# A change to a kernel

A Trainium2 kernel in Tile. Each change is traced through the code before it is run; then its result is given, and at the end why.

## The inputs

From the reference program:

~~~python
kernel_name = 'mk_seq_preln_d2_jaxref_r8_d6b3ec'
~~~

The reference program's inputs, by name, type and shape:

~~~text
L0_attn_x: float32 [2, 1024, 128]
L0_attn_Wq: float32 [16, 64, 128]
L0_attn_bq: float32 [16, 64]
L0_attn_Wk: float32 [16, 64, 128]
L0_attn_bk: float32 [16, 64]
L0_attn_Wv: float32 [16, 64, 128]
L0_attn_bv: float32 [16, 64]
L0_attn_proj: float32 [1024, 128]
L0_ffn_W: float32 [128, 128]
L0_ffn_Wp: float32 [32, 128]
L0_ffn_bp: float32 [32]
L0_ffn_sim: float32 [32, 4]
L0_ffn_temp: float32 [1]
L0_ffn_Wd0: float32 [1, 128]
L0_ffn_Wu0: float32 [128, 1]
L0_ffn_Wd1: float32 [2, 128]
L0_ffn_Wu1: float32 [128, 2]
L0_ffn_Wd2: float32 [4, 128]
L0_ffn_Wu2: float32 [128, 4]
L0_ffn_Wd3: float32 [8, 128]
L0_ffn_Wu3: float32 [128, 8]
L1_attn_W_k: float32 [128, 128]
L1_attn_W_v: float32 [128, 128]
L1_attn_W_o: float32 [128, 128]
L1_ffn_Wr1: float32 [128, 32]
L1_ffn_br1: float32 [32]
L1_ffn_Wr2: float32 [32, 8]
L1_ffn_br2: float32 [8]
L1_ffn_Ws1: float32 [128, 512]
L1_ffn_bs1: float32 [512]
L1_ffn_Ws2: float32 [512, 128]
L1_ffn_bs2: float32 [128]
L1_ffn_We1: float32 [8, 128, 512]
L1_ffn_be1: float32 [8, 512]
L1_ffn_We2: float32 [8, 512, 128]
L1_ffn_be2: float32 [8, 128]
~~~

## The kernel

This version passes the check below. Parts that the changes do not touch are left out, as marked.

~~~python
import math
from contextlib import ExitStack, contextmanager
import concourse.bass as bass
import concourse.tile as tile
from concourse import mybir
from concourse.masks import make_identity
from concourse._compat import with_exitstack
FP = mybir.dt.float32
AF = mybir.ActivationFunctionType
ALU = mybir.AluOpType
AX = mybir.AxisListType
P = 128
EPS = 1e-5
NEG = -1e30
@with_exitstack
def two_layers(ctx: ExitStack, tc: tile.TileContext, a: dict, out: bass.AP):
    nc = tc.nc
    V, S, G, T = nc.vector, nc.scalar, nc.gpsimd, nc.tensor
    B, SEQ, D = a["L0_attn_x"].shape
    H, DH, _ = a["L0_attn_Wq"].shape
    NC = H * DH // P
    NB = SEQ // P
    NT = B * NB
    TOK = B * SEQ
    NG = TOK // 512
    ranks = [a[f"L0_ffn_Wd{i}"].shape[0] for i in range(4)]
    roff = [sum(ranks[:i]) for i in range(4)]
    NR = sum(ranks)
    NP = a["L0_ffn_Wp"].shape[0]
    H1, DK = 16, 8
    NE, _, I = a["L1_ffn_We1"].shape
    NF = I // P
    NH = a["L1_ffn_Wr1"].shape[1]
    const = ctx.enter_context(tc.tile_pool(name="const", bufs=1))
    xnp = ctx.enter_context(tc.tile_pool(name="xnp", bufs=2))
    work = ctx.enter_context(tc.tile_pool(name="work", bufs=3))
    small = ctx.enter_context(tc.tile_pool(name="small", bufs=4))
    banks = {}
    @contextmanager
    def dealt(waits="pool", **tags):
        assert sum(n * size for n, size in tags.values()) == 8
        with tc.tile_pool(name="ps", bufs=1, space=bass.MemoryType.PSUM, reuse_waits=waits) as pool:
            banks.update(pool=pool, tags=tags)
            yield
    def bank(tag):
        n, size = banks["tags"][tag]
        return banks["pool"].tile([P, size, 512], FP, tag=tag, name=f"{tag}p", bufs=n)
    def big():
        return bank("big")
    def tr():
        return bank("tr").rearrange("p o (j q) -> p (o j) q", q=P)
    def acc():
        return bank("acc").rearrange("p o (j q) -> p (o j) q", q=P)
    def mm(o, lhsT, rhs, start=True, stop=True):
        T.matmul(o, lhsT=lhsT, rhs=rhs, start=start, stop=stop)
    def bcast(ap, axis, shape):
        return ap.unsqueeze(axis).to_broadcast(list(shape))
    x = const.tile([P, NT, D], FP, name="x")
# ... lines 59 to 62 left out
    ident = const.tile([P, P], FP, name="ident")
    make_identity(nc, ident)
    NS = (2 * SEQ + NE * (P - 1)) // P
    dram = ctx.enter_context(tc.tile_pool(name="dram", bufs=1, space=bass.MemoryType.DRAM))
    rows = [dram.tile([SEQ, D], FP, name=f"rows{b}") for b in range(B)]
    given = [dram.tile([NS * P, D], FP, name=f"given{b}") for b in range(B)]
    def rsqrt_parts(y, v, least, op):
        c = small.tile(list(v.shape), FP, tag="rsq", name="rsq")
        def bound():
            V.tensor_scalar(c, v, least, None, op)
        def guess():
            S.activation(y, c, AF.Ln)
            S.activation(y, y, AF.Exp, scale=-0.5)
        def refine():
            V.tensor_tensor(c, c, y, ALU.mult)
            V.tensor_tensor(c, c, y, ALU.mult)
            V.tensor_scalar(c, c, -0.5, 1.5, ALU.mult, ALU.add)
            V.tensor_tensor(y, y, c, ALU.mult)
        return bound, guess, refine
    def rsqrt(*of):
        for part in rsqrt_parts(*of):
            part()
    def layernorm_T():
        xnT = xnp.tile([P, TOK], FP, tag="xnT", name="xnT")
        for g in range(NG):
            mv = small.tile([P, 4, 2], FP, tag="mv", name="mv")
            for j in range(4):
                st = small.tile([P, V.BN_STATS_DIM], FP, tag="st", name="st")
                V.bn_stats(st, x[:, 4 * g + j, :])
                V.bn_aggr(mv[:, j, :], st)
            rstd = small.tile([P, 4], FP, tag="rstd", name="rstd")
            rsqrt(rstd, mv[:, :, 1], EPS, ALU.add)
            t = tr()
            for j in range(4):
                xn = work.tile([P, D], FP, tag="xn", name="xn")
# ... lines 98 to 104 left out
    def transposed(dst, src):
        n, m = src.shape
        t = tr()
        T.transpose(t[:m, 0, :n], src, ident[:n, :n])
        V.tensor_copy(dst, t[:m, 0, :n])
    wkT = const.tile([P, D], FP, name="wkT")
    m2 = const.tile([P, D], FP, name="m2")
    iota = const.tile([P, 1, NE], FP, name="iota")
    for e in range(NE):
        G.memset(iota[:, :, e : e + 1], float(NE - e))
    wr1 = const.tile([P, NH], FP, name="wr1")
    br1 = const.tile([NH, 1], FP, name="br1")
    wr2 = const.tile([NH, NE], FP, name="wr2")
    br2 = const.tile([P, 1, NE], FP, name="br2")
    be1 = const.tile([P, (NE + 1) * NF], FP, name="be1")
    be2 = const.tile([NE + 1, D], FP, name="be2")
    NQ = H1 // 4
    side_of = const.tile([P, 4], FP, name="side_of")
    pre = ExitStack()
    pp0 = pre.enter_context(tc.tile_pool(name="pre", bufs=1, side="right"))
    own = [pp0.tile([P, NB, H1, 32], FP, name="own0")]
    lT, rT = [[pp0.tile([P, SEQ], FP, name=f"{k}T0{g}") for g in range(2)] for k in "lr"]
    lT, rT = [lT], [rT]
    flat = lambda side, part: side.rearrange("p n h k -> p (n h) k")[:, :, part]
    def fill(side, eng):
        eng.memset(flat(side, slice(DK + 2, 32)), 0.0)
        eng.memset(flat(side, slice(DK + 2, DK + 3)), 1.0)
    def prepare(b, c, one, on, scratch):
        n = b * NB + 4 * c
        L = own[b][:, 4 * c : 4 * c + 4]
        w = {}
        def rows():
            qp = one()
            for j in range(4):
                mm(qp[:, j, :], xn2T[:, bass.ts(n + j, P)], wkT)
            q3 = qp.rearrange("p j (h k) -> p (j h) k", k=DK)
            (S.copy if on is S else V.tensor_copy)(flat(L, slice(0, DK)), q3)
            w["sq"] = scratch()
            G.tensor_tensor(w["sq"], flat(L, slice(0, DK)), flat(L, slice(0, DK)), ALU.mult)
        def squares():
            nsq = small.tile([P, 4 * H1], FP, tag="nsq", name="nsq", bufs=1)
            V.tensor_reduce(nsq, w["sq"], AX.X, ALU.add, negate=True)
            V.tensor_copy(flat(L, slice(DK, DK + 2)), bcast(nsq, 2, [P, 4 * H1, 2]))
        def turn(g, one=one, on=on):
            t = one()
            for j in range(4):
                T.transpose(t[:, j, :], L[:, j, 4 * g : 4 * g + 4, :].rearrange("p h k -> p (h k)"), ident)
            t = t.rearrange("p j q -> p (j q)")
            for k, dst in enumerate((lT[b][g], rT[b][g])):
                dst = dst[:, c * 512 : (c + 1) * 512]
                by, plus = side_of[:, 2 * k : 2 * k + 1], side_of[:, 2 * k + 1 : 2 * k + 2]
                if on is S:
                    S.activation(dst, t, AF.Identity, bias=plus, scale=by)
                else:
                    V.tensor_scalar(dst, t, by, plus, ALU.mult, ALU.add)
        return rows, squares, lambda *of: lambda: turn(*of)
    mid = ctx.enter_context(ExitStack())
    side = mid.enter_context(tc.tile_pool(name="side", bufs=1))
    W = NR + 4 + NP
    wall = side.tile([P, D + W], FP, name="wall")
    brow = side.tile([P, 1, W], FP, name="brow")
    wu = side.tile([P, 2, D], FP, name="wu")
    G.memset(wu, 0.0)
    downs = [side.tile([P, P], FP, name=f"down{i}") for i in range(2)]
# ... lines 169 to 171 left out
    with ExitStack() as l0:
        wp = l0.enter_context(tc.tile_pool(name="l0w", bufs=1))
        wqkvT = wp.tile([P, 3, H * DH], FP, name="wqkvT")
        RH = SEQ // H
        M2 = H // 2
        assert 2 * DH == P and 2 * RH == P and NC == NB and NB == 8
        proj = wp.tile([P, M2, D], FP, name="proj")
        bz = wp.tile([P, H], FP, name="bz")
        bqk = wp.tile([P, 2 * NC], FP, name="bqk")
        mask = wp.tile([P, SEQ], FP, name="mask")
# ... lines 182 to 188 left out
        qkv = l0.enter_context(tc.tile_pool(name="qkv", bufs=3))
        zp = l0.enter_context(tc.tile_pool(name="zp", bufs=3))
        early = l0.enter_context(ExitStack())
        early.enter_context(dealt(big=(2, 2), tr=(2, 1), acc=(2, 1)))
        stage = early.enter_context(tc.tile_pool(name="stage", bufs=1))
        nat = []
        for i, k in enumerate("qkv"):
            w = stage.tile([P, NC, D], FP, name=f"nat_{k}")
# ... lines 197 to 201 left out
        bnat = stage.tile([2 * NC, P], FP, name="bnat")
        for i, k in enumerate("qk"):
            nc.gpsimd.dma_start(
                bnat[i * NC : (i + 1) * NC, :],
                a[f"L0_attn_b{k}"].rearrange("(c two) d -> c (two d)", two=2),
            )
        vnat = stage.tile([H, 2, DH], FP, name="vnat")
# ... lines 209 to 216 left out
        for k, src in names.items():
            raw[k] = stage.tile(list(src.shape), FP, name=f"raw_{k}")
            nc.gpsimd.dma_start(raw[k], src)
        raw["wd"] = stage.tile([NR, D], FP, name="raw_wd")
        raw["wu"] = stage.tile([P, P], FP, name="raw_wu")
# ... lines 222 to 229 left out
        simI = stage.tile([NP, 4 + NP], FP, name="simI")
        nc.gpsimd.dma_start(simI[:, :4], a["L0_ffn_sim"])
        bp = stage.tile([NP, 1], FP, name="bp")
        nc.gpsimd.dma_start(bp, a["L0_ffn_bp"].unsqueeze(1))
        temp = stage.tile([P, 1], FP, name="temp")
# ... lines 235 to 239 left out
        raw["be1"] = stage.tile([(NE + 1) * NF, P], FP, name="raw_be1")
# ... lines 241 to 245 left out
        xn2T = xnp.tile([P, TOK], FP, tag="xnT", name="xn2T")
        for i in range(3):
            for c0 in range(0, NC, 4):
                t = tr()
                for c in range(4):
# ... lines 251 to 253 left out
        def sides_of_rows():
            row = stage.tile([P, 4, 4, 32], FP, name="row")
            G.memset(row, 0.0)
            for k, part, value in (
                (0, slice(0, DK), 1.0), (0, slice(DK + 1, DK + 2), 1.0), (1, slice(DK, DK + 1), 1.0),
                (2, slice(0, DK), 2.0), (2, slice(DK, DK + 1), 1.0), (3, slice(DK + 1, DK + 2), 1.0),
            ):
                G.memset(row[:, k, :, part], value)
            row = row.rearrange("p k h j -> p k (h j)")
            G.tensor_tensor(row, row, bcast(ident, 1, [P, 4, P]), ALU.mult)
            V.tensor_reduce(side_of, row, AX.X, ALU.add)
        def small_weights():
# ... lines 266 to 276 left out
            sq = stage.tile([NP, 4], FP, name="simsq")
            V.tensor_tensor(sq, sim, sim, ALU.mult)
            ones = stage.tile([NP, P], FP, name="ones")
# ... lines 280 to 282 left out
            colscale = stage.tile([P, 4], FP, name="colscale")
            rsqrt(colscale, t[:, 0, :4], 1e-24, ALU.max)
            V.tensor_scalar(temp, temp, float(math.log(1.0 / 0.01)), None, ALU.min)
            S.activation(temp, temp, AF.Exp)
            V.tensor_scalar(colscale, colscale, temp, None, ALU.mult)
            t = tr()
            mm(t[:, 0, :4], raw["wp"], sim)
            V.tensor_tensor(wall[:, sc : sc + 4], t[:, 0, :4], colscale, ALU.mult)
            V.tensor_copy(simI[:, 4:], ident[:NP, :NP])
            V.tensor_scalar(ones, ones, bp, None, ALU.mult)
            t = tr()
            mm(t[:, 0, : 4 + NP], ones, simI)
# ... lines 295 to 297 left out
            wvT = stage.tile([P, D], FP, name="wvT")
            woT = stage.tile([P, D], FP, name="woT")
            transposed(wvT, raw["wv"])
            transposed(woT, raw["wo"])
            bd = stage.tile([P, D], FP, name="bd")
            t = tr()
            mm(t[:, 0, :], wvT, wkT)
            V.tensor_scalar(bd, t[:, 0, :], 1.0 / math.sqrt(DK), None, ALU.mult)
            bd3 = bd.rearrange("p (h k) -> p h k", k=DK)
            G.affine_select(
# ... lines 308 to 317 left out
        SC = 1.0 / math.sqrt(DH)
        def project(unit):
            b, c = divmod(unit["n"], NC)
            q = unit["q"] = qkv.tile([P, NB, 2, DH], FP, tag="q", name="q")
            k = unit["k"] = qkv.tile([P, SEQ], FP, tag="k", name="k")
            v = unit["v"] = qkv.tile([P, NB, P], FP, tag="v", name="v", bufs=4)
            cols = bass.ts(c, P)
            def heads(which, xs):
                t = acc().rearrange("p j q -> p (j q)")
                for hh in range(2):
                    hs = slice(hh * DH, (hh + 1) * DH)
                    mm(t[hs, :], wqkvT[:, which, c * P + hh * DH : c * P + (hh + 1) * DH], xs)
                return t
            def do_q(j, xs):
                t = heads(0, xs)
                S.activation(
                    q[:, 4 * j : 4 * j + 4].rearrange("p i r u -> p i u r"),
                    t.rearrange("p (i u r) -> p i u r", r=2, u=DH),
                    AF.Identity, bias=bqk[:, c : c + 1], scale=-SC,
                )
            def do_k(j, xs):
                t = heads(1, xs)
                V.tensor_scalar(k[:, bass.ts(j, 512)], t, bqk[:, NC + c : NC + c + 1], None, ALU.add)
            def do_v(j, xs):
                t = acc()
                for i in range(4):
                    for half in range(2):
                        hs = slice(half * DH, (half + 1) * DH)
                        mm(t[hs, i, :], xs[:, i * P + half * DH : i * P + (half + 1) * DH], wqkvT[:, 2, cols])
                S.copy(v[:, 4 * j : 4 * j + 4, :], t)
            out = []
            for f in (do_q, do_k, do_v):
                for j in range(SEQ // 512):
                    xs = xnT[:, b * SEQ + j * 512 : b * SEQ + (j + 1) * 512]
                    out.append(lambda f=f, j=j, xs=xs: f(j, xs))
            return out
        def scores(it):
            i, unit = it["i"], it["unit"]
            n = (i + 1) * P
            it["sc"] = [bank("sc").rearrange("p c q -> p (c q)")[:, :n] for hh in range(2)]
            for o in range(0, n, 512):
                w = min(512, n - o)
                for hh in range(2):
                    hs = slice(hh * DH, (hh + 1) * DH)
                    mm(
                        it["sc"][hh][:, o : o + w],
                        unit["q"][hs, i].rearrange("p r u -> p (r u)"), unit["k"][hs, o : o + w],
                    )
        def weigh(it):
            n = (it["i"] + 1) * P
            it["sum"] = small.tile([P, 2], FP, tag="sums", name="sums")
            it["p"] = []
            for hh in range(2):
                nmax = small.tile([P, 1], FP, tag="nmax", name="nmax")
                p = pp.tile([P, SEQ], FP, tag=f"p{hh}", name=f"p{hh}")
                V.tensor_tensor_reduce(
                    out=p[:, :n], in0=it["sc"][hh], in1=mask[:, SEQ - n :],
                    scale=1.0, scalar=-NEG, op0=ALU.add, op1=ALU.min, accum_out=nmax,
                )
                S.activation(
                    p[:, :n], p[:, :n], AF.Exp, bias=nmax, scale=-1.0,
                    accum_out=it["sum"][:, hh : hh + 1],
                )
                it["p"].append(p)
        def divide(it):
            n = (it["i"] + 1) * P
            r = small.tile([P, 2], FP, tag="rz", name="rz")
            V.reciprocal(r, it["sum"])
            for hh in range(2):
                p = it["p"][hh]
                G.tensor_scalar(p[:, :n], p[:, :n], r[:, hh : hh + 1], SC, ALU.mult, ALU.mult)
        def flip(it, *heads):
            i, g = it["i"], it["i"] // 2
            group = it["group"]
            for hh in heads:
                if i % 2 == 0:
                    group["pT", hh] = tp.tile(
                        [P, 2 * g + 2, 2, 2, DH], FP, tag=f"pT{g}{hh}", name=f"pT{g}{hh}"
                    )
            t = bank("flip").rearrange("p r (j u) -> p r j u", u=DH)
            for k, hh in enumerate(heads):
                it["t", hh] = t[:, :, 4 * k : 4 * k + i + 1, :]
                for j in range(i + 1):
                    for r in range(2):
                        rs = slice(r * DH, (r + 1) * DH)
                        T.transpose(it["t", hh][:, r, j, :], it["p"][hh][rs, bass.ts(j, P)], ident[rs, rs])
        def keep(it, hh):
            i = it["i"]
            copy = (V.tensor_copy, S.copy)[hh]
            copy(
                it["group"]["pT", hh][:, : i + 1, i % 2].rearrange("p j r u -> p r j u"), it["t", hh]
            )
        def attend(group):
            g, unit = group["g"], group["unit"]
            v = unit["v"]
            z = zs[:, 256 * (g // 2) : 256 * (g // 2) + 256]
            def head(hh):
                for j in range(2 * g + 2):
                    i0 = max(0, j - 2 * g)
                    for r in range(2):
                        mm(
                            z[r * DH : (r + 1) * DH, hh * P + i0 * DH : (hh + 1) * P],
                            v[:, j, hh * DH : (hh + 1) * DH],
                            group["pT", hh][:, j, i0:, r, :],
                            start=j == 0, stop=j == 2 * g + 1,
                        )
            def leave():
                zT, c = unit["zT"], unit["n"] % NC
                V.tensor_tensor(
                    zT[:, :, :, 16 * g : 16 * g + 16].rearrange("p m h q -> p h q m"),
                    z.rearrange("p (h q m) -> p h q m", h=2, m=M2),
                    bz[:, 2 * c : 2 * c + 2].unsqueeze(2).unsqueeze(3).to_broadcast([P, 2, 16, M2]), ALU.add,
                )
                if g == 3:
                    ends.append(unit)
            if g < 2:
                return [lambda: (head(0), head(1), leave())]
            return [lambda: head(0), lambda: (head(1), leave())]
        def finish(unit):
            o2 = acc()
            n, zT = unit["n"], unit["zT"]
            for m in range(M2):
                for hh in range(2):
                    mm(
                        o2[hh * DH : (hh + 1) * DH, 0, :], zT[:, m, hh, :], proj[:, m, :],
                        start=m == 0, stop=m == M2 - 1,
                    )
            V.tensor_tensor(x[:, n, :], o2[:, 0, :], x[:, n, :], ALU.add)
        def measure(pair, j):
            st = small.tile([P, V.BN_STATS_DIM], FP, tag="st", name="st")
            V.bn_stats(st, x[:, pair["n0"] + j, :])
            V.bn_aggr(pair["mv"][:, j, :], st)
        def normed(pair, both):
            n0 = pair["n0"]
            def first():
                pair["mv"] = small.tile([P, 2, 2], FP, tag="mv2", name="mv2")
                measure(pair, 0)
            def start():
                measure(pair, 1)
                pair["rstd"] = small.tile([P, 2], FP, tag="rstd2", name="rstd2")
                pair["parts"] = rsqrt_parts(pair["rstd"], pair["mv"][:, :, 1], EPS, ALU.add)
                pair["parts"][0]()
            def guess():
                pair["parts"][1]()
            def end():
                pair["parts"][2]()
                xn = pair["xn"] = side.tile([P, 2, D], FP, tag="xn2", name="xn2", bufs=2)
                for j in range(2):
                    G.tensor_scalar(
                        xn[:, j, :], x[:, n0 + j, :], pair["mv"][:, j, 0:1], pair["rstd"][:, j : j + 1],
                        ALU.subtract, ALU.mult,
                    )
            return ([first] if both else []) + [start, guess, end]
        def turned(xs, dst):
            t = spare[0]()
            for j in range(xs.shape[1]):
                for half in range(2):
                    hs = slice(half * DH, (half + 1) * DH)
                    mm(t[hs, j, :], xs[:, j, hs], ident)
            spare[1](dst, t[:, : xs.shape[1], :].rearrange("p j q -> p (j q)"))
        def tokens(lhsT, rhs, n, tag):
            t = spare[0]().rearrange("p j q -> p (j q)").rearrange("p (t q) -> p t q", t=2)
            for j in range(2):
                for half in range(2):
                    hs = slice(half * DH, (half + 1) * DH)
                    mm(t[hs, j, :n], lhsT(j)[:, hs], rhs(j))
            o = side.tile([P, 2, n], FP, tag=tag, name=tag)
            spare[1](o, t[:, :, :n])
            return o
        s2 = [P, 2, 4]
        def feed_forward(n0):
            pair = {"n0": n0}
            pair["mv"] = small.tile([P, 2, 2], FP, tag="mv2", name="mv2")
            x2 = x[:, n0 : n0 + 2, :]
            def turn():
                xT = pair["xT"] = side.tile([P, 2 * P], FP, tag="xT", name="xT")
                turned(pair["xn"], xT)
            def project():
                pair["o"] = tokens(lambda j: pair["xT"][:, bass.ts(j, P)], lambda j: wall, D + W, "o")
            def split():
                o = pair["o"]
                G.tensor_tensor(x2, x2, o[:, :, :D], ALU.add)
                r = pair["r"] = side.tile([P, 2, W], FP, tag="r", name="r")
                G.tensor_tensor(r, o[:, :, D:], brow.to_broadcast([P, 2, W]), ALU.add)
                p2 = pair["p2"] = side.tile([P, 2, NP], FP, tag="p2", name="p2")
                G.tensor_tensor(p2, r[:, :, NR + 4 :], r[:, :, NR + 4 :], ALU.mult)
            def rank():
                red = pair["red"] = small.tile([P, 2], FP, tag="red2", name="red2")
                V.tensor_reduce(red, pair["p2"], AX.X, ALU.add)
                pair["norm"] = small.tile([P, 2], FP, tag="norm2", name="norm2")
                pair["parts"] = rsqrt_parts(pair["norm"], red, 1e-24, ALU.max)
                pair["parts"][0]()
            def guess_norm():
                pair["parts"][1]()
            def scale():
                pair["parts"][2]()
                lg = pair["lg"] = small.tile(s2, FP, tag="lg2", name="lg2")
                V.tensor_tensor(lg, pair["r"][:, :, NR : NR + 4], bcast(pair["norm"], 2, s2), ALU.mult)
            def order():
                lg = pair["lg"]
                top = small.tile([P, 2], FP, tag="top2", name="top2")
                hot = pair["hot"] = small.tile(s2, FP, tag="hot2", name="hot2")
                V.tensor_reduce(top, lg, AX.X, ALU.max)
                V.tensor_tensor(hot, lg, bcast(top, 2, s2), ALU.is_equal)
                V.tensor_tensor(lg, lg, bcast(top, 2, s2), ALU.subtract)
            def soften():
                S.activation(pair["lg"], pair["lg"], AF.Exp)
            def choose():
                red, hot, lg, r = pair["red"], pair["hot"], pair["lg"], pair["r"]
                V.tensor_tensor(hot, hot, iota[:, :, :4].to_broadcast(s2), ALU.mult)
                V.tensor_reduce(red, hot, AX.X, ALU.max)
                V.tensor_tensor(hot, hot, bcast(red, 2, s2), ALU.is_equal)
                V.tensor_tensor(hot, hot, lg, ALU.mult)
                V.tensor_reduce(red, lg, AX.X, ALU.add)
                V.reciprocal(red, red)
                V.tensor_tensor(hot, hot, bcast(red, 2, s2), ALU.mult)
            def weight():
                hot, r = pair["hot"], pair["r"]
                d = pair["d"] = downs[(n0 // 2) % 2]
                for e in range(4):
                    part = slice(roff[e], roff[e] + ranks[e])
                    V.tensor_tensor(
                        d.rearrange("p (t k) -> p t k", t=2)[:, :, part], r[:, :, part],
                        hot[:, :, e : e + 1].to_broadcast([P, 2, ranks[e]]), ALU.mult,
                    )
            def turn_down():
                dT = pair["dT"] = side.tile([P, P], FP, tag="dT", name="dT")
                turned(pair["d"].unsqueeze(1), dT)
            def up():
                pair["u"] = tokens(lambda j: pair["dT"], lambda j: wu[:, j, :], D, "u")
            def add():
                G.tensor_tensor(x2, x2, pair["u"], ALU.add)
            def turn_again():
                turned(pair["xn"], xn2T[:, n0 * P : (n0 + 2) * P])
            start, guess, end = normed(pair, False)
            first2, start2, guess2, end2 = normed(pair, True)
            plan = [
                (4, start), (5, guess), (6, end), (14, turn), (17, project), (17, split), (18, rank),
                (19, guess_norm), (20, scale), (22, order), (23, soften), (24, choose), (24, weight),
                (25, turn_down), (29, up), (29, add), (30, first2), (32, start2), (33, guess2), (34, end2),
                (37, turn_again),
            ]
            if n0 >= NT - 6:
                plan = [
                    (4, start), (5, guess), (6, end), (7, turn), (8, project), (8, split), (10, rank),
                    (11, guess_norm), (12, scale), (12, order), (13, soften), (14, choose), (14, weight),
                    (15, turn_down), (16, up), (16, add), (18, first2), (18, start2), (19, guess2), (20, end2),
                    (21, turn_again),
                ]
            if n0 >= NT - 4:
                plan = [(at - 2, f) for at, f in plan]
            firsts = (guess, turn, project, guess_norm, soften, turn_down, up, guess2, turn_again)
            return pair, [(at, f in firsts, f) for at, f in plan]
        def scratch():
            q = qkv.tile([P, NB, 2, DH], FP, tag="q", name="sq").rearrange("p i r u -> p (i r u)")
            return q[:, : 4 * H1 * DK].rearrange("p (n k) -> p n k", k=DK)
        def ahead():
            (rows0, squares0, turn0), (rows1, squares1, turn1) = [
                prepare(0, c, acc, S, scratch) for c in range(2)
            ]
            turns.extend([turn0, turn1])
            return [rows0, lambda: (squares0(), rows1()), lambda: (squares1(), turn0(0)())] + [
                turn1(0), turn0(1), turn1(1)
            ]
        units = [{"n": n} for n in range(B * NC)]
        for unit in units:
            groups = [{"g": g, "unit": unit} for g in range(NB // 2)]
            unit["items"] = [{"unit": unit, "group": groups[i // 2], "i": i} for i in range(NB)]
        items = []
        for n in range(-1, len(units)):
            for i in range(4):
                if n >= 0:
                    items.append(units[n]["items"][4 + i])
                if n + 1 < len(units):
                    items.append(units[n + 1]["items"][i])
        transposed(bz, vnat.rearrange("h r d -> h (r d)"))
        V.tensor_scalar(bz, bz, SC, None, ALU.mult)
        V.tensor_scalar(bqk[:, :NC], bqk[:, :NC], -SC, None, ALU.mult)
        small_weights()
        sides_of_rows()
        early.close()
        pp = l0.enter_context(tc.tile_pool(name="pp", bufs=3))
        tp = l0.enter_context(tc.tile_pool(name="tp", bufs=1))
        l0.enter_context(dealt(sc=(2, 2), flip=(1, 2), z=(1, 1), acc=(1, 1)))
        for piece in project(units[0]):
            piece()
        zs = bank("z")[:, 0, :]
        longs, shorts, later, ends = [], [], [], []
        LAG = 2
        order = {
            mybir.EngineType.PE, mybir.EngineType.DVE, mybir.EngineType.Activation, mybir.EngineType.Pool
        }
        l0.enter_context(tc.manual_schedule(engines=order))
        fill(own[0], G)
        n = 0
        events = {}
        turns = []
        pair = None
        while n < len(items) + LAG or longs or shorts or ends or later:
            it = items[n] if n < len(items) else None
            old = items[n - LAG] if LAG <= n < len(items) + LAG else None
            now = events.pop(n, [])
            if it and it["i"] == 0:
                u = it["unit"]["n"]
                it["unit"]["zT"] = zp.tile([P, M2, 2, RH], FP, tag="zT", name="zT")
                later += project(units[u + 1]) if u + 1 < len(units) else ahead()
            both = old and old["i"] < 4
            if old:
                flip(old, *range(1 + both))
                keep(old, 0)
            if 1 <= n <= len(items):
                divide(items[n - 1])
            if it:
                scores(it)
            if old:
                if not both:
                    flip(old, 1)
                keep(old, 1)
            for first, f in now:
                if first:
                    f()
            if it:
                weigh(it)
            for first, f in now:
                if not first:
                    f()
            if shorts and (not it or it["i"] >= 4):
                shorts.pop(0)()
            if longs and (not it or it["i"] < 4 or it["unit"] is units[-1]):
                longs.pop(0)()
            if ends and (not it or it["i"] == 2 or it["unit"] is units[-1]):
                unit = ends.pop(0)
                finish(unit)
                if unit["n"] % 2 == 0:
                    pair, plan = feed_forward(unit["n"])
                    events.setdefault(n + 6, []).append((False, lambda pair=pair: measure(pair, 0)))
                else:
                    for at, first, f in plan:
                        events.setdefault(n + at, []).append((first, f))
            elif later and not (it and it["i"] == 5):
                later.pop(0)()
            if old and old["i"] % 2:
                (longs if old["i"] >= 4 else shorts).extend(attend(old["group"]))
            n += 1
    sides = [e for at in sorted(events) for e in sorted(events[at], key=lambda e: not e[0])]
    def first_max(hot, top, l, red, shape):
        V.tensor_reduce(top, l, AX.X, ALU.max)
        V.tensor_tensor(hot, l, bcast(top, 2, shape), ALU.is_equal)
        V.tensor_tensor(hot, hot, iota[:, :, : shape[2]].to_broadcast(shape), ALU.mult)
        V.tensor_reduce(red, hot, AX.X, ALU.max)
        V.tensor_tensor(hot, hot, bcast(red, 2, shape), ALU.is_equal)
    s8 = [P, NB, NE]
    xnT1 = []
    shared = {}
    def route(b, one, rp, cst):
        n0 = b * NB
        r = {}
        shared.setdefault("rp", rp)
        new = lambda k, shape, dt=FP: r.setdefault(k, rp.tile(shape, dt, name=f"{k}_{b}"))
        tokens = lambda c: slice((n0 + 4 * c) * P, (n0 + 4 * c + 4) * P)
        def stats(c):
            mv = r["mv"] if c else new("mv", [P, NB, 2])
            for j in range(4 * c, 4 * c + 4):
                st = small.tile([P, V.BN_STATS_DIM], FP, tag="st", name="st")
                V.bn_stats(st, x[:, n0 + j, :])
                V.bn_aggr(mv[:, j, :], st)
        def bound():
            new("rstd", [P, NB])
            r["parts"] = rsqrt_parts(r["rstd"], r["mv"][:, :, 1], EPS, ALU.add)
            r["parts"][0]()
        def guess():
            r["parts"][1]()
        def refine():
            r["parts"][2]()
            new("xn", [P, NB, D])
        def normal(c):
            for j in range(4 * c, 4 * c + 4):
                G.tensor_scalar(
                    r["xn"][:, j, :], x[:, n0 + j, :], r["mv"][:, j, 0:1], r["rstd"][:, j : j + 1],
                    ALU.subtract, ALU.mult,
                )
            nc.sync.dma_start(
                rows[b][4 * c * P : 4 * (c + 1) * P, :].rearrange("(j p) e -> p j e", p=P),
                r["xn"][:, 4 * c : 4 * c + 4, :],
            )
        def turn(c):
            if not xnT1:
                xnT1.append(xnp.tile([P, TOK], FP, tag="xnT", name="xnT1"))
            t = one()
            for j in range(4):
                T.transpose(t[:, j, :], r["xn"][:, 4 * c + j, :], ident)
            V.tensor_copy(xnT1[0][:, tokens(c)], t.rearrange("p j q -> p (j q)"))
        def hidden(c):
            t = one().rearrange("p j q -> p (j q)")
            mm(t[:NH, :], wr1, xnT1[0][:, tokens(c)])
            hT = r["hT"] = rp.tile([NH, 512], FP, tag="rh", name="rh", bufs=1)
            V.tensor_scalar(hT, t[:NH, :], br1, 0.0, ALU.add, ALU.max)
        def logits(c):
            t = one()
            lg = r["lg"] if c else new("lg", s8)
            for j in range(4):
                mm(t[:, j, :NE], r["hT"][:, bass.ts(j, P)], wr2)
            V.tensor_tensor(
                lg[:, 4 * c : 4 * c + 4, :], t[:, :, :NE], br2.to_broadcast([P, 4, NE]), ALU.add
            )
        def gates():
            lg, red = r["lg"], new("red", [P, NB])
            V.tensor_reduce(red, lg, AX.X, ALU.max)
            V.tensor_tensor(lg, lg, bcast(red, 2, s8), ALU.subtract)
        def soften():
            S.activation(r["lg"], r["lg"], AF.Exp)
        def divide():
            lg, red = r["lg"], r["red"]
            V.tensor_reduce(red, lg, AX.X, ALU.add)
            V.reciprocal(red, red)
            V.tensor_tensor(lg, lg, bcast(red, 2, s8), ALU.mult)
        def best():
            lg = r["lg"]
            first_max(new("hot0", s8), new("top0", [P, NB]), lg, r["red"], s8)
            V.scalar_tensor_tensor(
                lg.rearrange("p n e -> p (n e)"), r["hot0"].rearrange("p n e -> p (n e)"), -4.0,
                lg.rearrange("p n e -> p (n e)"), ALU.mult, ALU.add,
            )
        def second():
            first_max(new("hot1", s8), new("top1", [P, NB]), r["lg"], r["red"], s8)
            m = new("m", [P, NB + 1, NE])
            V.memset(m[:, NB:, :], 0.0)
            V.tensor_tensor(m[:, :NB, :], r["hot0"], r["hot1"], ALU.add)
        def rank():
            m = r["m"].rearrange("p n e -> p (n e)")
            t = one().rearrange("p j q -> p (j q)")[:, : (NB + 1) * NE]
            mm(t, cst["before"], m, stop=False)
            for s in range(1, NB + 1):
                mm(t[:, s * NE :], cst["ones"], m[:, : (NB + 1 - s) * NE], start=False, stop=s == NB)
            V.tensor_copy(new("rk", [P, NB + 1, NE]).rearrange("p n e -> p (n e)"), t)
        def place():
# ... lines 754 to 762 left out
            V.tensor_reduce(first, cmp, AX.X, ALU.add)
            V.tensor_scalar(nt, first, float(P), None, ALU.mult)
            V.tensor_tensor(rk[:, :NB, :], rk[:, :NB, :], bcast(nt, 1, s8), ALU.add)
        def slots():
            at = new("at", [P, 2, NB])
            for k in range(2):
                V.tensor_tensor(r["cmp"], r[f"hot{k}"], r["rk"][:, :NB, :], ALU.mult)
                V.tensor_reduce(at[:, k, :], r["cmp"], AX.X, ALU.add)
            V.tensor_copy(new("idx", [P, 2, NB], mybir.dt.int32), at)
        NC2 = 2 * NB
        def tiles():
            at = r["at"].rearrange("p k n -> p (k n)")
            ge = new("ge", [P, NC2, NS + 1])
            V.tensor_tensor(
                ge, bcast(at, 2, [P, NC2, NS + 1]), cst["edge"].to_broadcast([P, NC2, NS + 1]), ALU.is_ge
            )
            place = new("place", [P, NC2])
            V.tensor_reduce(place, ge, AX.X, ALU.add)
            V.tensor_scalar(place, place, -float(P), None, ALU.mult)
            V.tensor_tensor(place, place, at, ALU.add)
        def numbers():
            ge = r["ge"]
            V.tensor_tensor(ge[:, :, :NS], ge[:, :, :NS], ge[:, :, 1:], ALU.subtract)
            less = new("less", [P, NC2])
            V.tensor_tensor(less, cst["token"].rearrange("p k n -> p (k n)"), r["place"], ALU.subtract)
            V.tensor_tensor(ge[:, :, :NS], ge[:, :, :NS], bcast(less, 2, [P, NC2, NS]), ALU.mult)
            new("hot", [P, NC2, P])
        def mark(i0):
            for i in range(i0, i0 + 4):
                V.tensor_scalar(
                    r["hot"][:, i, :], cst["lane"], r["place"][:, i : i + 1], None, ALU.is_equal
                )
        def table():
            t = one().rearrange("p j q -> p (j q)")[:, :NS]
            for i in range(NC2):
                mm(t, r["hot"][:, i, :], r["ge"][:, i, :NS], start=i == 0, stop=i == NC2 - 1)
            V.tensor_scalar(
                new("from", [P, NS], mybir.dt.int32), t, cst["token"][:, 0, 0:1], float(P), ALU.add, ALU.add
            )
        def fetch(q):
            xs = r.setdefault("xs", {})[q] = shared["rp"].tile([P, 4, D], FP, tag="xs", name="xs", bufs=3)
            for j in range(min(4, NS - 4 * q)):
                G.indirect_dma_start(
                    out=xs[:, j, :], out_offset=None, in_=rows[b][:, :],
                    in_offset=bass.IndirectOffsetOnAxis(ap=r["from"][:, 4 * q + j : 4 * q + j + 1], axis=0),
                )
        r["fetch"] = fetch
        def owners():
            g = new("own", [1, NS, NE - 1])
            V.tensor_tensor(
                g, bcast(cst["edge"][:1, 0, :NS], 2, [1, NS, NE - 1]),
                bcast(r["nt"][:1, 1:], 1, [1, NS, NE - 1]), ALU.is_ge,
            )
            e = new("owner", [1, NS])
            V.tensor_reduce(e, g, AX.X, ALU.add)
            V.tensor_scalar(new("row", [1, NS], mybir.dt.int32), e, float(EW), None, ALU.mult)
        def differ():
            V.tensor_tensor(r["top1"], r["top1"], r["top0"], ALU.subtract)
        def soften_two():
            S.activation(r["top1"], r["top1"], AF.Exp, scale=0.5)
        def weights():
            a0, a1 = r["top0"], r["top1"]
            V.tensor_scalar(a0, a1, 1.0, None, ALU.add)
            V.reciprocal(a0, a0)
            V.tensor_tensor(a1, a1, a0, ALU.mult)
            w9 = new("w9", [P, NB, NE + 1])
            V.memset(w9[:, :, NE : NE + 1], 1.0)
            for k in range(2):
                V.tensor_tensor(r[f"hot{k}"], r[f"hot{k}"], bcast(r[f"top{k}"], 2, s8), ALU.mult)
            V.tensor_tensor(w9[:, :, :NE], r["hot0"], r["hot1"], ALU.add)
        def turn_weights(c):
            t = one()
            for j in range(4):
                T.transpose(t[: NE + 1, j, :], r["w9"][:, 4 * c + j, :], ident)
            V.tensor_copy(new(f"wt{c}", [NE + 1, 4, P]), t[: NE + 1])
        cut = lambda g, *of: [lambda c=c: g(c) for c in of]
        f = cut(stats, 0, 1) + [bound, guess, refine] + cut(normal, 0, 1)
        for c in range(2):
            f += [lambda c=c, g=g: g(c) for g in (turn, hidden, logits)]
        f += [gates, soften, divide, best, second, rank, place, slots, tiles, numbers]
        f += cut(mark, 0, 4, 8, 12) + [table, owners]
        f += [differ, soften_two, weights] + cut(turn_weights, 0, 1)
        return r, f
    spare[:] = tr, V.tensor_copy
    def aside():
        for _ in range(min(3, len(sides))):
            first, f = sides.pop(0)
            f()
            if first:
                return
    late = ctx.enter_context(tc.tile_pool(name="late", bufs=1))
    EW = I + NF * D + NF
    wx = late.tile([P, NE, EW], FP, name="wx")
    ws1 = late.tile([P, I], FP, name="ws1")
    ws2 = late.tile([P, NF, D], FP, name="ws2")
    cst = {
        k: late.tile(shape, FP, name=k) for k, shape in (
# ... lines 860 to 881 left out
    with ExitStack() as l1:
        lp = l1.enter_context(tc.tile_pool(name="l1", bufs=1))
        ep = l1.enter_context(tc.tile_pool(name="ep", bufs=3))
        own.append(lp.tile([P, NB, H1, 32], FP, name="own1"))
        fill(own[1], G)
        first = ExitStack()
        fq = first.enter_context(tc.tile_pool(name="first", bufs=1, side="right"))
        for k, sT in (("l", lT), ("r", rT)):
            sT[0] += [fq.tile([P, SEQ], FP, name=f"{k}T0{g}") for g in range(2, NQ)]
            sT.append([lp.tile([P, SEQ], FP, name=f"{k}T1{g}") for g in range(NQ)])
# ... lines 892 to 900 left out
        def weigh(it):
            b, g, half, tt = it["at"]
            e = ep.tile([P, 4, 512], FP, tag="e", name="e", bufs=2)
            sc = [big(), big()]
            for h in range(4):
                r = slice(h * 32, (h + 1) * 32)
                mm(sc[h // 2][:, h % 2, :], lT[b][g][r, bass.ts(tt, P)], rT[b][g][r, bass.ts(half, 512)])
            for pr in range(2):
                S.activation(e[:, 2 * pr : 2 * pr + 2, :], sc[pr], AF.Exp, scale=1.0 / math.sqrt(DK))
            it["e"] = e
        state = {}
        def gather(it):
# ... lines 913 to 921 left out
            if tt == NB - 1:
                cs = ep.tile([P, 4, P], FP, tag="cs", name="cs", bufs=2)
                V.tensor_copy(cs, state["c"])
                return cs
            return None
        ctxs = {}
        def settle(it, cs):
# ... lines 929 to 933 left out
            r = small.tile([P, 16, 1], FP, tag="rc", name="rc")
            V.reciprocal(r, t4[:, :, DK + 2 : DK + 3])
            if g == 0:
                ctxs[b, half] = ep.tile([P, 4, NQ, 4 * DK], FP, tag="ctx", name="ctx", bufs=2)
# ... lines 938 to 947 left out
            def turn():
                t = tr()
                for j in range(4):
                    T.transpose(t[:, j, :], cx[:, j].rearrange("p g k -> p (g k)"), ident)
                w["cT"] = ep.tile([P, 4, P], FP, tag="cT", name="cT", bufs=1)
                V.tensor_copy(w["cT"], t)
            def leave():
                o4 = tr()
                for j in range(4):
                    mm(o4[:, j, :], w["cT"][:, j, :], m2)
                n = b * NB + 4 * half
                V.tensor_tensor(x[:, n : n + 4, :], o4, x[:, n : n + 4, :], ALU.add)
            return [turn, leave]
        soon = [turns[c](g, tr, V) for g in range(2, NQ) for c in range(2)]
        rest = [constants]
        for c in range(2):
            rows1, squares1, turn1 = prepare(
                1, c, tr, V, lambda: ep.tile([P, 4 * H1, DK], FP, tag="cs", name="sq", bufs=2)
            )
            rest += [rows1, squares1] + [turn1(g) for g in range(NQ)]
        items = [
            {"at": (b, g, half, tt)}
            for b in range(B)
# ... lines 971 to 975 left out
        def biases():
            V.tensor_copy(
                wx[:, :, I + NF * D :], be1[:, : NE * NF].rearrange("p (e f) -> p e f", e=NE)
            )
        done = None
        pieces = []
        l1.enter_context(tc.manual_schedule(engines=order))
        after = []
        for n in range(len(items) + 4):
            if n == len(items) // 2 + 1:
                first.close()
                pre.close()
                r0 = ctx.enter_context(tc.tile_pool(name="r0", bufs=1, side="right"))
                routed[0], pieces = route(0, tr, r0, cst)
                pieces += [biases, lambda: routed[0]["fetch"](0), lambda: routed[0]["fetch"](1)]
            if n < len(items):
                weigh(items[n])
            if done is not None:
                after = settle(*done)
                done = None
            elif after:
                after.pop(0)()
            elif soon and (n % 2 or not sides):
                soon.pop(0)()
            elif sides:
                aside()
            elif rest:
                rest.pop(0)()
            elif n > len(items) // 2 + 3 and pieces:
                pieces.pop(0)()
            if 1 <= n <= len(items):
                cs = gather(items[n - 1])
                if cs is not None:
                    done = (items[n - 1], cs)
    with ExitStack() as f1:
        f1.enter_context(dealt(up=(4, 1), tr=(2, 1), acc=(2, 1)))
        fp = f1.enter_context(tc.tile_pool(name="f1", bufs=1))
        oview = out.rearrange("b (n p) e -> p (b n) e", p=P)
        hidden = f1.enter_context(tc.tile_pool(name="hidden", bufs=2))
# ... lines 1015 to 1020 left out
        def stage(job):
            if "g" not in job:
                row = nc.values_load(
                    routed[job["b"]]["row"][0:1, job["t"] : job["t"] + 1], engines=[mybir.EngineType.DVE],
                    min_val=0, max_val=(NE - 1) * EW, skip_runtime_bounds_check_because="it is a count of comparisons with NE - 1 experts",
                )
                w = job["w"] = fp.tile([P, EW], FP, tag="w", name="w", bufs=4)
                V.tensor_copy(w, wxf[:, bass.ds(row, EW)])
        def turn(job):
            if "g" not in job and job["t"] % 4 == 0:
                xs = routed[job["b"]]["xs"][job["t"] // 4]
                n = min(4, NS - job["t"])
                t = tr()
                for j in range(n):
                    T.transpose(t[:, j, :], xs[:, j, :], ident)
                xsT = returned["xsT"] = fp.tile([P, 4, P], FP, tag="xsT", name="xsT", bufs=2)
                V.tensor_copy(xsT[:, :n, :], t[:, :n, :])
            if "g" not in job:
                job["x"] = returned["xsT"][:, job["t"] % 4, :]
        def up(job):
            if "g" in job:
                h = job["h"] = hidden.tile([P, NF, 512], FP, tag="h", name="h")
                for f in range(NF):
                    t = bank("up").rearrange("p o q -> p (o q)")
                    mm(t, ws1[:, bass.ts(f, P)], xnT[:, bass.ts(job["g"], 512)])
                    S.activation(h[:, f, :], t, AF.Silu, bias=be1[:, NE * NF + f : NE * NF + f + 1])
            else:
                w = job["w"]
                h = job["h"] = hidden.tile([P, NF, P], FP, tag="hs", name="hs", bufs=3)
                t = bank("up").rearrange("p o (f q) -> p (o f) q", f=NF)
                for f in range(NF):
                    mm(t[:, f, :], w[:, bass.ts(f, P)], job["x"])
# ... lines 1053 to 1056 left out
        def down(job):
            h = job["h"]
            if "g" in job:
# ... lines 1060 to 1068 left out
                o = fp.tile([P, 4, D], FP, tag="out", name="out", bufs=2)
# ... lines 1070 to 1079 left out
            if t % 4 == 3 or t == NS - 1:
                q, n = t - t % 4, t % 4 + 1
                y = fp.tile([P, 4, D], FP, tag="y", name="y", bufs=3)
# ... lines 1083 to 1086 left out
        def fetch(b, j):
            y = returned[b, j] = fp.tile([P, 2, D], FP, tag="back", name="back", bufs=4)
            for k in range(2):
                G.indirect_dma_start(
                    out=y[:, k, :], out_offset=None, in_=given[b][:, :],
                    in_offset=bass.IndirectOffsetOnAxis(ap=routed[b]["idx"][:, k, j : j + 1], axis=0),
                )
        def combine(b, j):
            for k in range(2):
                V.scalar_tensor_tensor(
                    x[:, b * NB + j, :], returned[b, j][:, k, :], routed[b][f"top{k}"][:, j : j + 1],
                    x[:, b * NB + j, :], ALU.mult, ALU.add,
                )
        f1.enter_context(tc.manual_schedule(engines=order))
        after = {}
        at = lambda n, f, *of: after.setdefault(n, []).append(lambda: f(*of))
        NQS = -(-NS // 4)
        for i in range(2, 2 * NQS):
            b, q = divmod(i, NQS)
            n = 4 * (i - 3) if i < NQS else NS - 2 * (NQS + 3 - i) if i < NQS + 3 else NS + 4 * (i - NQS - 3)
            at(max(n, 0), lambda b, q: routed[b]["fetch"](q), b, q)
        for j in range(NB):
# ... lines 1109 to 1118 left out
        stage(jobs[0])
        turn(jobs[0])
        stage(jobs[1])
        for n in range(len(jobs) + 1):
            if n + 1 < len(jobs):
                turn(jobs[n + 1])
            if n < len(jobs):
                up(jobs[n])
            if n + 2 < len(jobs):
                stage(jobs[n + 2])
            if n:
                down(jobs[n - 1])
            for f in after.get(n, []):
                f()
            for _ in range(min(2, len(pieces))):
                pieces.pop(0)()
_INS = [
# ... lines 1136 to 1142 left out
def kernel(**inputs):
# ... lines 1144 to 1150 left out
    for name in _INS:
        v = _np.ascontiguousarray(inputs[name])
        arrays[f"in_{name}_dram"] = v
        args[name] = nc.dram_tensor(
# ... lines 1155 to 1157 left out
    out = nc.dram_tensor("out_0_dram", shape, _mybir.dt.from_np(_np.dtype("float32")), kind="ExternalOutput").ap()
# ... lines 1159 to 1163 left out
~~~

## The check

Each version is built for the chip and then run in the instruction-level simulator with its race detector on. The run must end, and the outputs must be finite and agree with the reference within bounds. A version can fail by a data race, a semaphore race, a deadlock, NaN or inf, wrong values, a read of memory that it has not written, or a refusal by the build. The simulator fills memory that was never written with NaN and refuses most reads of bytes that still belong to an earlier tile. Tile gives a tile its slot at its first write; tiles of one tag take their slots in the order in which the code first writes them, while other ready work may be reordered; a deadlock over slots is found when the kernel is built.

## Change 1, to the kernel above

~~~diff
--- before.py
+++ after.py
@@ -428,7 +428,8 @@
                     z.rearrange("p (h q m) -> p h q m", h=2, m=M2),
                     bz[:, 2 * c : 2 * c + 2].unsqueeze(2).unsqueeze(3).to_broadcast([P, 2, 16, M2]), ALU.add,
                 )
-                if g == 3:
+                unit["left"] -= 1
+                if not unit["left"]:
                     ends.append(unit)
             if g < 2:
                 return [lambda: (head(0), head(1), leave())]
@@ -557,6 +558,13 @@
                 (25, turn_down), (29, up), (29, add), (30, first2), (32, start2), (33, guess2), (34, end2),
                 (37, turn_again),
             ]
+            if n0 == NT - 8:
+                plan = [
+                    (4, start), (5, guess), (6, end), (9, turn), (13, project), (13, split), (14, rank),
+                    (15, guess_norm), (16, scale), (18, order), (19, soften), (20, choose), (20, weight),
+                    (21, turn_down), (25, up), (25, add), (26, first2), (26, start2), (27, guess2), (28, end2),
+                    (29, turn_again),
+                ]
             if n0 >= NT - 6:
                 plan = [
                     (4, start), (5, guess), (6, end), (7, turn), (8, project), (8, split), (10, rank),
@@ -564,7 +572,6 @@
                     (15, turn_down), (16, up), (16, add), (18, first2), (18, start2), (19, guess2), (20, end2),
                     (21, turn_again),
                 ]
-            if n0 >= NT - 4:
                 plan = [(at - 2, f) for at, f in plan]
             firsts = (guess, turn, project, guess_norm, soften, turn_down, up, guess2, turn_again)
             return pair, [(at, f in firsts, f) for at, f in plan]
@@ -579,7 +586,7 @@
             return [rows0, lambda: (squares0(), rows1()), lambda: (squares1(), turn0(0)())] + [
                 turn1(0), turn0(1), turn1(1)
             ]
-        units = [{"n": n} for n in range(B * NC)]
+        units = [{"n": n, "left": NB // 2} for n in range(B * NC)]
         for unit in units:
             groups = [{"g": g, "unit": unit} for g in range(NB // 2)]
             unit["items"] = [{"unit": unit, "group": groups[i // 2], "i": i} for i in range(NB)]
@@ -588,8 +595,10 @@
             for i in range(4):
                 if n >= 0:
                     items.append(units[n]["items"][4 + i])
-                if n + 1 < len(units):
+                if n + 2 < len(units):
                     items.append(units[n + 1]["items"][i])
+        items += [units[-1]["items"][i] for i in (2, 3, 0, 1)]
+        tail = items.index(units[-2]["items"][4])
         transposed(bz, vnat.rearrange("h r d -> h (r d)"))
         V.tensor_scalar(bz, bz, SC, None, ALU.mult)
         V.tensor_scalar(bqk[:, :NC], bqk[:, :NC], -SC, None, ALU.mult)
@@ -617,10 +626,12 @@
             it = items[n] if n < len(items) else None
             old = items[n - LAG] if LAG <= n < len(items) + LAG else None
             now = events.pop(n, [])
-            if it and it["i"] == 0:
+            if it and "zT" not in it["unit"]:
                 u = it["unit"]["n"]
                 it["unit"]["zT"] = zp.tile([P, M2, 2, RH], FP, tag="zT", name="zT")
-                later += project(units[u + 1]) if u + 1 < len(units) else ahead()
+                later += project(units[u + 1]) if u + 1 < len(units) else []
+            if n == tail:
+                later += ahead()
             both = old and old["i"] < 4
             if old:
                 flip(old, *range(1 + both))
@@ -641,11 +652,11 @@
             for first, f in now:
                 if not first:
                     f()
-            if shorts and (not it or it["i"] >= 4):
+            if shorts and (it is None or it["i"] >= 4 or n >= tail):
                 shorts.pop(0)()
-            if longs and (not it or it["i"] < 4 or it["unit"] is units[-1]):
+            if longs and (it is None or it["i"] < 4 or n >= tail):
                 longs.pop(0)()
-            if ends and (not it or it["i"] == 2 or it["unit"] is units[-1]):
+            if ends and (it is None or it["i"] == 2 or n >= tail):
                 unit = ends.pop(0)
                 finish(unit)
                 if unit["n"] % 2 == 0:
~~~

### Trace

1. Hunks in order.
- `leave`: `unit["left"]` counts down; `ends.append` fires at zero instead of at `g == 3`.
- `feed_forward`: a new plan for `n0 == NT - 8`; the shift by -2 now covers all `n0 >= NT - 6`. It touches `side` tags `xn2`, `xT`, `o`, `r`, `dT`, `u` and `small` tags.
- `units`: a `left` field of `NB // 2` = 4.
- Item order: the last unit's short items move to the end as i = 2, 3, 0, 1; `tail` is an index.
- Loop: `zT` is made at a unit's first item; `ahead()` is queued at `tail`.
- Pops of `shorts`, `longs`, `ends` are allowed for `n >= tail`.

2. Item list. `NB == NC == 8`; `own` and the routes use b = 0 and 1, so B = 2, 16 units, NT = 16. Unit 0 shorts sit at 0..3; n = 0..13 give 8 items each, 4..115; unit 14 longs are 116..119, unit 15 longs 120..123, then i = 2, 3, 0, 1 at 124..127. That is 128 items, none lost. `items.index` compares dicts: `"n"` differs across units, and `"g"` or `"i"` differs within one, so no recursion is entered; `tail` = 116.

3. Are q, k, v of unit 15 written before `scores` at n = 120? `project(units[15])` is queued when unit 14 first appears, n = 109. Pops: 109, 111, 112, 114, 115, 116 (110 is i = 5; 113 is i = 2 and runs `finish` of unit 12). All six pieces are emitted by 116. For unit 15, `else []` adds nothing. Closed.

4. `ahead()` at 116. Unit 13's g = 3 joins `longs` at 116, is popped at 117 and 118, and is finished at 118. So `rows0` comes at 119, `squares0` and `rows1` at 120 (117 is i = 5), then 121 is skipped, 122 `squares1`, 123 `finish` of unit 14, and 124..126 the rest. Can `sq` take a slot still read? Tag `q` has 3 slots: q15 replaces q12, the first `sq` replaces q13 (last score 114), the second q14 (last score 119). The second is written at 120, after those scores in program order, so no cycle. `xn2T` for batch 0 needs units 0..7: unit 7 finishes at 73, and its `turn_again` at 73 + 37 = 110, before 119.

5. Reversed short groups. `flip` makes `group["pT", hh]` when `i % 2 == 0`; the orders 2, 3 and 0, 1 keep the even item first. `attend` is queued at the odd one: n = 127 for g = 1, 129 for g = 0. `pT` tags have one slot each. Unit 14's g = 2 heads run at 120 and 121, unit 15's `keep` for i = 4 at 122. Unit 14's g = 3 heads run at 122 and 123, unit 15's i = 6 at 124. Unit 14's g = 1 is used at 118, rewritten at 126. Every reader precedes the next tile's first write.

6. Does any head clear a partial sum in bank `z`? The Trainium skill's PSUM page says that a starting matmul clears the written bits of the whole bank in the quadrants it writes, not the data. Each `head(hh)` runs all its j before another head begins; the r halves use different quadrants. A long's `head(0)` is complete before a short's `start=j == 0` comes between its two pieces, and shorts use columns 0..255, longs 256..511. Data remain for `leave`. The longs queue is first in, first out, so head(0) of g = 3 cannot precede `leave` of g = 2. Nothing is lost.

7. Can `finish` run early or twice? Normal units: g = 0, 1 leave first, g = 3 last, so the count reaches zero as before. Unit 14: g = 0 at 114, g = 1 at 118, g = 2 at 121, g = 3 at 123, `finish` at 123. Unit 15: g = 2 at 125, g = 3 at 127, g = 1 at 128, g = 0 at 130, `finish` at 130. `while` admits n = 130 because `shorts` is not empty. All of `zT` is written before each read. With 3 `zT` slots, unit 15's takes that of unit 12, read at 113.

8. Plan order within pairs. Unit u finishes at 8u + 17 up to 12. For n0 = 8 the listed steps keep dependency order: `order` 18 (after `weigh`), `soften` 19 (before it), `choose` and `weight` 20, `turn_down` 21, `up` and `add` 25, then `first2` and `start2` in list order at 26. For n0 = 10, `start` is at 107 while `measure(pair, 0)` is at 97 + 6 = 103. For n0 = 12: 119 against 120. For n0 = 14: 129 against 132. The tightest gap holds.

9. Do single-slot tiles overlap across pairs? Pair 6 (73), 8 (89), 10 (105), 12 (118).
- `r`: written 90, 102, 111, 124; last reads by `weight` at 97, 109, 117, 130.
- `xT`: written 87, 98, 110, 123; read 90, 102, 111, 124.
- `dT`: written 98, 110, 118, 131; read 102, 114, 119, 132.
- `downs` alternate: index 0 for pairs 8 and 12, read at 110, rewritten at 130; index 1 for 6 and 10, read at 98, rewritten at 117.
- `o` and `u` are consumed at the n that writes them.

10. `xn2`, two slots, by first write: 6a 79, 8a 95, 6b 107, 10a 109, 8b 117, 12a 122, 10b 123, 14a 134, 12b 136. Reuse: 10a takes 8a (read 98); 8b takes 6b (read 110); 12a takes 10a (read 110); 10b takes 8b (read 118); 14a takes 12a (read 123); 12b takes 10b (read 124). No wait points forward. `mv2` and `rsq`, with four slots and lives of a few trips, are also free.

11. Leftover `sides`. The loop ends at 131. Pair 12 has 8 steps left (`turn_down` at 131 onward), pair 14 has 21. Old timing gives finishes at 119 and 131 with the end at 132, the same offsets, so the plan steps that pairs 12 and 14 leave to the second layer stay the same. At 136 the sort gives `project` of 14, `end` of 12, `split` of 14: independent. `rest`, which needs `xn2T` of batch 1, comes only after `elif sides`.

12. Banks: `acc` has one slot; each user's evacuation is emitted with it, so moved pieces only queue. The lines that set `spare` for this phase are left out; its use there is unaltered.

13. Weighing: no fault was found. The riskiest new access is the early `ahead()` with its `sq` scratch over q14; the scores at 119 precede `rows1` at 120, which closes it. Next is the compressed plan of pairs 8 and 10, closed by the slot tables. The forecast is a pass.

Verdict before the run: it passes the check (chance of passing: 90 in 100).

### Result

The version passed the check. It also gave the right result on a Trainium2 chip.

## Why change 1 passed

A near version deadlocked:

~~~text
DeadlockException: Deadlock detected!
Tile r_7358 (needed by I-7359, InstTensorTensor from kernel.py::502) is waiting for a slot of tag 'r' (without tag= or offset=, a tile's tag is its name) of pool 'side' (bufs=1); all of that tag's slots are held by r_7010.
If the tiles on a line above must be live at the same time, raise bufs= for their tag or give some of them another tag.
  line 1163, in kernel: with _tile.TileContext(nc) as tc:
~~~

From that version to this one:

~~~diff
--- before.py
+++ after.py
@@ -559,4 +559,11 @@
                 (37, turn_again),
             ]
+            if n0 == NT - 8:
+                plan = [
+                    (4, start), (5, guess), (6, end), (9, turn), (13, project), (13, split), (14, rank),
+                    (15, guess_norm), (16, scale), (18, order), (19, soften), (20, choose), (20, weight),
+                    (21, turn_down), (25, up), (25, add), (26, first2), (26, start2), (27, guess2), (28, end2),
+                    (29, turn_again),
+                ]
             if n0 >= NT - 6:
                 plan = [
~~~

The near version broke at tag `r` of pool `side`, whose tile `split` writes and `weight` reads last. It has one slot (`bufs=1`). The units of pair 8 finish by trip 89, those of pair 10 by trip 105. This version pulls the plan of `n0 >= NT - 6` forward by two, so pair 10's `split` writes the next `r` at 105 + 6 = 111. The added `n0 == NT - 8` plan puts pair 8's `split` at 102 and `weight` at 109, so the reader is emitted first.

Without that hunk pair 8 keeps the default plan: `split` at 106, `weight` at 113. Pair 10's `r` is then written at 111 while pair 8's still waits for its reader. The message says this: `r_7358` waits for a slot held by `r_7010`. The message does not name the pairs; by the trips, only pairs 10 and 8 overlap in this tag. Likely closing the cycle: the stuck Pool write at 111 holds back the `divide` of 112; the `flip` of 113 and the Vector copy in its `keep` wait for that, and this copy is emitted ahead of `weight`.

In the older kernel pair 10's `split` was at 113, the same trip as `weight`, and pair 8's events were inserted first.

The rule, from the message and the code: under a manual schedule, a single-slot tile's last reader must be emitted before the next tile's first write if that reader is held back, directly or through other engines' work, behind this write.

The trace in hindsight. The forecast was right. Step 9 decided it, by listing `r` written at 90, 102, 111, 124 against last reads 97, 109, 117, 130; the pair 109 before 111 is exactly what the near version loses. Recounted, the item positions, finish trips, slot tables and drain counts hold, but two lists are short. Step 10 leaves out 4b, written at 57 + 34 = 91 and last read at 94, so the order there is 6a, 4b, 8a and 6b follows 4b or 6a. Steps 1 and 9 leave out `p2`, a one-slot tag that `split` writes and `rank` reads within two trips. Neither gap changes a verdict. Step 13 ranked the `sq` scratch above the compressed plans, though the near version broke in the latter. Step 12 rested on left-out lines for `spare`. The build and the chip run settle the doubt over slot cycles in steps 4, 9 and 10 for this version.

To carry over. When one pair's plan is pulled earlier under a manual schedule, recompute for each `bufs=1` tag the trip of the previous pair's last reader against the trip of the new first write, including the pair just before the shifted range.
